# Sixteen selective-scan layers over image and text tokens, followed by expert layers

A Trainium2 kernel in raw Bass, and a series of changes to it. Each change is traced through the code, then its result is given.

`run_layers` treats 16 sequences times 16 layers as 256 units, and every engine runs its own step for the same u; together they finish unit u - 1 and work on units u, u + 1, u + 2 and u + 3 at once, and on the squares of u + 4. For each of the 16 steps s, called states below (each covers four states of 32 channels in each tile), the scalar engine writes the decay, the GpSimd engine writes `dbu`, and the vector engine scans into a ring of eight `h` slots and multiplies by the broadcast C rows. The tensor engine folds those products into `y_ps`, which `ve_gate` reads once per unit. The sync engine stores `dt` and `dtu` to DRAM and loads them back replicated. Counting semaphores order all of this: `reached` adds a bias of 32 that `raise_counts` supplies, and `wait` uses plain counts.

## The inputs

The reference program's inputs, by name, type and shape:

~~~text
x: float32 [16, 224, 224, 3]
txt: float32 [16, 128, 192]
L0_tok_W: float32 [3840, 192]
L0_tok_b: float32 [192]
L0_attn_in_proj_w: float32 [16, 768, 192]
L0_attn_conv_w: float32 [16, 384, 1, 4]
L0_attn_conv_b: float32 [16, 384]
L0_attn_x_proj_w: float32 [16, 80, 384]
L0_attn_dt_proj_w: float32 [16, 384, 48]
L0_attn_dt_proj_b: float32 [16, 384]
L0_attn_A_log: float32 [16, 384, 16]
L0_attn_D: float32 [16, 384]
L0_attn_out_proj_w: float32 [16, 192, 384]
L0_attn_norm_w: float32 [16, 192]
L0_attn_final_norm_w: float32 [192]
L0_ffn_gate_weight: float32 [16, 192]
L0_ffn_Wg: float32 [16, 768, 192]
L0_ffn_Wu: float32 [16, 768, 192]
L0_ffn_Wd: float32 [16, 192, 768]
L0_ffn_Ws_g: float32 [384, 192]
L0_ffn_Ws_u: float32 [384, 192]
L0_ffn_Ws_d: float32 [192, 384]
~~~

## The kernel

This version passes the check below. Parts that the changes do not touch are left out, as marked.

~~~python
from contextlib import ExitStack
import numpy as np
import concourse.bass as bass
from concourse import mybir
ALU = mybir.AluOpType
ACT = mybir.ActivationFunctionType
F32 = mybir.dt.float32
BF16 = mybir.dt.bfloat16
F16 = mybir.dt.float16
I32 = mybir.dt.int32
U32 = mybir.dt.uint32
B = 16
IMG, P, C_IN = 224, 16, 3
G = IMG // P
HP = P // 2
PATCHES = G * G
TXT = 128
L = PATCHES + TXT
T = B * L
H = 192
HC = H // 2
I, N, R, KC, NL = 384, 16, 48, 4, 16
IT = I // 128
XROWS = 112
RB = R + 1
NQ = 4
UNITS = B * NL
BANK = 512
YW = IT * L // 2
NR = 4
RING = 8
DRING = 4
EPS = 1e-5
HALF_ULP = 2.0 ** -24
E_N = 16
CAP = -(-T // E_N * 2)
FE, FS = 768, 384
EF, SF = FE // 128, FS // 128
CH = 8
CW = T // CH
TS = 108
TPL = L // TS
TPC = CW // TS
SL = CAP // TS
assert CAP == CW == TPC * TS and L == TPL * TS and CAP == SL * TS and CAP == 2 * L
BIAS = 32
def wait(eng, s, value):
    if not isinstance(value, int) or value > 0:
        eng.wait_ge(s, value)
def after(eng, s, value):
    if not isinstance(value, int) or value > 0:
        eng.wait_ge(s, value + 1)
def start_counts(eng, *sems):
    for s in sems:
        eng.sem_inc(s, 1)
def reached(eng, s, count):
    if not isinstance(count, int) or count > 0:
        eng.wait_ge(s, count + BIAS)
def raise_counts(eng, *sems):
    for s in sems:
        eng.sem_inc(s, BIAS)
def embed(nc, cst, x_T, ins, raw_tables):
# ... lines 63 to 76 left out
    NX = 2 * n_in
# ... lines 78 to 89 left out
    with ExitStack() as ctx:
        def sb(name, shape, dt=F32):
            return ctx.enter_context(nc.sbuf_tensor(name, shape, dt))
        def sem(name):
            return ctx.enter_context(nc.semaphore(name))
# ... lines 95 to 98 left out
        acc = ctx.enter_context(nc.psum_tensor("tok_acc", [HC, 4, BANK], F32))
# ... lines 100 to 107 left out
        with nc.Block() as block:
            @block.sync
            def _(sp):
                sp.dma_start(w[:, :, :, :].rearrange("p k c d -> p (k c d)"), tok_w).then_inc(s_w, 16)
                sp.dma_start(bias[:, :], tok_b).then_inc(s_w, 16)
                for i, (r, c, at, n, image) in enumerate(chunks):
                    wait(sp, s_mm, 2 * (i - 1))
                    sp.dma_start(x_in[i % 2][:, :, 0:n], patches[:, :, at:at + n]).then_inc(s_x[i % 2], 16)
                for c in range(2):
# ... lines 117 to 120 left out
            def _(dve):
# ... lines 122 to 126 left out
                for q in range(4):
# ... lines 128 to 132 left out
                    for out, a, b in ((3, w[:, 0, 2 * q:2 * q + 2, :], k_of(keep_h, keep_w)),
# ... lines 134 to 136 left out
                                      (0, v(0), k_of(oh, ow))):
                        wait(dve, s_v, done)
                        dve.tensor_tensor(v(out), a, b, ALU.add).then_inc(s_v, 1)
                        done += 1
            @block.tensor
            def _(pe):
                pe.wait_ge(s_v, 20)
                for i, (r, c, at, n, image) in enumerate(chunks):
                    pe.wait_ge(s_x[i % 2], 16 * (i // 2 + 1))
                    for half in range(2):
                        wait(pe, s_ev, 2 * i + half - 3)
                        for kc in range(8):
                            hy, hx = kc // 4, kc // 2 % 2
# ... lines 150 to 156 left out
            def _(act):
# ... lines 158 to 167 left out
                for i, (r, c, at, n, image) in enumerate(chunks):
                    for half in range(2):
# ... lines 170 to 174 left out
                        elif "b" in shape:
                            src = src.rearrange("p (b c) -> p b c", **shape)
                        act.activation(out, src, ACT.Identity, bias=bias[:, half:half + 1]).then_inc(s_ev, 1)
def first_norm(nc, cst, x_T, h_rows):
    with ExitStack() as ctx:
        sq = ctx.enter_context(nc.sbuf_tensor("ln_sq", [HC, 2, L], F32))
        rs = ctx.enter_context(nc.sbuf_tensor("ln_rs", [HC, L], F32))
        ps = ctx.enter_context(nc.psum_tensor("ln_ps", [HC, 2, BANK], F32))
        s_st = ctx.enter_context(nc.semaphore("s_ln_store"))
        s_mean = ctx.enter_context(nc.semaphore("s_ln_mean"))
        s_cen = ctx.enter_context(nc.semaphore("s_ln_centred"))
        s_sq = ctx.enter_context(nc.semaphore("s_ln_squares"))
        s_var = ctx.enter_context(nc.semaphore("s_ln_var"))
        s_rs = ctx.enter_context(nc.semaphore("s_ln_rs"))
        s_out = ctx.enter_context(nc.semaphore("s_ln_out"))
# ... lines 190 to 192 left out
            def _(sp):
                sp.dma_start(h_rows, x_T[:, :, :].rearrange("p c t -> p (c t)")).then_inc(s_st, 16)
                sp.wait_ge(s_st, 16)
            def tokens(b):
                return slice(b * L, b * L + L) if isinstance(b, int) else bass.ds(b * L, L)
            def all_sequences(eng, step):
                step(-1, scale=False)
                with eng.Fori(0, B - 1) as b:
                    step(b)
                step(B - 1, centre=False)
# ... lines 203 to 249 left out
MAIN_SET = "exp_and_others"
LOG_SET = "natural_log"
FREED = 2 + RING + 1 + 1 + 2 + 1 + 1
def run_layers(nc, cst, x_T, params, weights, b_rows, dt_rows, dtu_rows):
    ident, ones96, sel_c, fold = cst["ident"], cst["ones96"], cst["sel_c"], cst["fold"]
    with ExitStack() as ctx:
        def sb(name, shape, dt=F32):
            return ctx.enter_context(nc.sbuf_tensor(name, shape, dt))
        def sem(name):
            return ctx.enter_context(nc.semaphore(name))
# ... lines 260 to 283 left out
        dtu = sb("dtu", [128, IT, L])
        dt_rep = sb("dt_rep", [128, NR, IT, L])
        dtu_rep = sb("dtu_rep", [128, NR, IT, L])
        y_gated = sb("y_gated", [128, IT, L])
        b_rep = sb("b_rep", [128, NQ, L])
        dbu = [sb(f"dbu{i}", [128, IT, L]) for i in range(DRING)]
        h = [sb(f"h{i}", [128, IT, L]) for i in range(RING)]
        ps = ctx.enter_context(nc.psum_tensor("ps", [128, 8, BANK], F32))
        ps_flat = ps[:, :, :].rearrange("p b c -> p (b c)")
# ... lines 293 to 300 left out
        s_cbc = sem("s_cbc")
        s_prod = sem("s_prod")
        s_sum = sem("s_sum")
        s_skip = sem("s_skip")
        s_gate = sem("s_gate")
# ... lines 306 to 332 left out
        s_bst = sem("s_bst")
        s_bq = [sem(f"s_bq{q}") for q in range(NQ)]
        s_dst = [sem("s_dst_dt"), sem("s_dst_dtu")]
        s_dtr = [sem(f"s_dtr{r}") for r in range(NR)]
        s_dur = [sem(f"s_dur{r}") for r in range(NR)]
        s_held = sem("s_held")
        s_go = sem("s_go")
        s_wu, s_wx, s_wz, s_wo, s_wc, s_wd = (sem("s_wu"), sem("s_wx"), sem("s_wz"), sem("s_wo"), sem("s_wc"),
                                              sem("s_wd"))
        def cols(unit):
            if isinstance(unit, int):
                return slice(unit % B * L, unit % B * L + L)
            return bass.ds(unit % B * L, L)
        def layer(unit):
            return (unit if not isinstance(unit, int) else max(unit, 0)) // B
        def pick(table, width, unit):
            la = layer(unit) % NL
            return table[:, la * width:(la + 1) * width] if isinstance(la, int) else table[:, bass.ds(la * width, width)]
        def te_bcast(pe, u, par, q):
            if q == 0:
                reached(pe, s_cq, u + 1)
            reached(pe, s_prod, 16 * u + 4 * q + 1)
            pe.matmul(c_ps, sel_c[64:80, q, :], c_rows[par][64:80, :], start=True, stop=True).then_inc(s_cbc, 1)
        def te_sum(pe, u, m):
            reached(pe, s_prod, 16 * u + 2 * m + 3)
            if m == 0:
                reached(pe, s_gate, u + 1)
            for half in range(2):
                for s in (2 * m, 2 * m + 1):
                    r = s % NR
                    src = h[s % RING][:, :, :].rearrange("p i t -> p (i t)")
                    mm = pe.matmul(y_ps[32 * r:32 * r + 32, half, :], fold[:, :], src[:, half * YW:(half + 1) * YW],
                                   start=(m in (0, 1)), stop=(m % 8 in (6, 7)))
            mm.then_inc(s_sum, 1)
        SKIPS = ((0, 0, 0, L), (1, 0, L, YW), (1, 1, 0, 2 * L - YW), (2, 1, 2 * L - YW, YW))
        def te_skip(pe, u, par, i):
            it, half, lo, hi = SKIPS[i]
            if i == 0:
                reached(pe, s_ua, u + 1)
                wait(pe, s_wd, 16 * (layer(u) + 1))
            at = half * YW + lo - it * L
            mm = pe.matmul(y_ps[:, half, lo:hi], w_d[:, it, :], u_act[par][:, it, at:at + hi - lo],
                           start=False, stop=False)
            if i == len(SKIPS) - 1:
                mm.then_inc(s_skip, 1)
        def te_z(pe, p, par, it):
            if it == 0:
                wait(pe, s_wz, 16 * (layer(p) + 1))
                reached(pe, s_lnss, p + 3)
            else:
# ... lines 383 to 387 left out
        def te_out(pe, u, half, lone=False):
            if half == 0:
                reached(pe, s_gate, u + 1)
                wait(pe, s_wo, 16 * ((u + B - 1) // B + 1))
                if lone:
                    reached(pe, s_dtev, 3 * u + 6)
                else:
                    reached(pe, s_zev, 3 * (u + 1) + 3)
            else:
                reached(pe, s_oev, 2 * u + 1)
            pe.matmul(pj[0:HC, :], ident[0:HC, 0:HC], x_T[:, half, cols(u + B - 1)], start=True, stop=False)
            for it in range(IT):
                mm = pe.matmul(pj[0:HC, :], w_o[:, it, half * HC:(half + 1) * HC], y_gated[:, it, :],
                               start=False, stop=(it == IT - 1))
            mm.then_inc(s_out, 1)
        def te_u(pe, k, par, it, scan, b1):
            if it == 0:
                reached(pe, s_xn, k + 1)
                wait(pe, s_wu, 16 * (layer(k) + 1))
                if scan:
                    reached(pe, s_oev, 2 * k - 2)
                elif b1:
# ... lines 410 to 418 left out
        def te_conv(pe, k, it):
            if it == 0:
                wait(pe, s_wc, 16 * (layer(k) + 1))
                reached(pe, s_ur, 3 * k + 3)
            else:
# ... lines 424 to 428 left out
        def te_ss(pe, j, b1):
            reached(pe, s_sq, j + 1)
            if b1:
                reached(pe, s_dtev, 3 * (j - 2) + 3)
            else:
                reached(pe, s_lnss, j)
            for c in range(2):
                mm = pe.matmul(pj[0:HC, :], ones96[:, :], sq[:, c, :], start=(c == 0), stop=(c == 1))
            mm.then_inc(s_ss, 1)
        def te_xp(pe, k, par):
            reached(pe, s_cvev, 3 * k + 3)
            reached(pe, s_ua, k + 1)
            wait(pe, s_wx, 32 * (layer(k) + 1))
            for it in range(IT):
                mm = pe.matmul(pj[0:XROWS, :], w_x[:, it, :], u_act[par][:, it, :], start=(it == 0), stop=(it == IT - 1))
            mm.then_inc(s_xp, 1)
        def te_dt(pe, k, it):
            if it == 0:
                reached(pe, s_xpev, k + 1)
            else:
                reached(pe, s_dtev, 3 * k + it)
            pe.matmul(pj, w_dt[:, it * 128:it * 128 + 128], xp_rows[0:RB, :], start=True, stop=True).then_inc(s_dtp, 1)
        def tensor_step(pe, u, par, scan=True, a1=True, b1=True):
            p, k, j = u + 1, u + 2, u + 3
            for n in range(N):
                if scan and n % 4 == 1:
                    te_bcast(pe, u, par, n // 4)
                if scan and n % 2 == 1:
                    te_sum(pe, u, n // 2 - 1)
                if n == 0:
                    te_ss(pe, j, b1)
                if n in (1, 2, 3) and b1:
                    te_z(pe, p, 1 - par, n - 1)
                if n in (8, 9) and scan:
                    te_skip(pe, u, par, 2 * n - 16)
                    te_skip(pe, u, par, 2 * n - 15)
                if n in (4, 5) and scan:
                    te_out(pe, u, n - 4)
                if n in (6, 7, 8) and a1:
                    te_u(pe, k, par, n - 6, scan, b1)
                if n in (9, 10, 11) and a1:
                    te_conv(pe, k, n - 9)
                if n == 12 and a1:
                    te_xp(pe, k, par)
                if n in (13, 14, 15) and a1:
                    te_dt(pe, k, n - 13)
        def se_decay(act, u, s):
            if s == 0:
                reached(act, s_pA, u + 1)
            if s < NR:
                wait(act, s_dtr[s], 16 * (u + 1))
            reached(act, s_scan, 16 * u + s - 1)
            for it in range(IT):
                ins = act.activation(decay[s % 2][:, it * L + 1:(it + 1) * L], dt_rep[:, s % NR, it, 1:L], ACT.Exp,
                                     scale=A_cur[:, it * N + s:it * N + s + 1])
            ins.then_inc(s_exp, 1)
        def se_copy_A(act, u):
            reached(act, s_exp, 16 * u)
            act.copy(A_cur[:, :], pick(A_all, IT * N, u)).then_inc(s_pA, 1)
        def se_copy_cb(act, k):
            reached(act, s_cvev, 3 * k)
            act.copy(cb_cur[:, :], pick(cb_all, IT, k)).then_inc(s_pB, 1)
        def se_copy_nw(act, j):
            reached(act, s_xw, j)
            act.copy(nw_cur[:, :], pick(nw_all, 2, j)).then_inc(s_pN, 1)
        def se_z(act, p, it):
            reached(act, s_z, 3 * p + it + 1)
            if it == 0:
                reached(act, s_za, p)
            act.copy(z_pre[:, it, :], pj).then_inc(s_zev, 1)
        def se_out(act, u, half):
            reached(act, s_out, 2 * u + half + 1)
            act.sem_inc(s_held, 1)
            act.copy(x_T[:, half, cols(u + B - 1)], pj[0:HC, :]).then_inc(s_oev, 1)
        def se_ur(act, k, it):
            reached(act, s_u, 3 * k + it + 1)
            if it == 0:
                reached(act, s_cv, 3 * k)
            act.copy(u_raw[:, it, KC - 1:], pj).then_inc(s_ur, 1)
        def se_conv(act, k, it):
            reached(act, s_cv, 3 * k + it + 1)
            if it == 0:
                reached(act, s_pB, k + 1)
                reached(act, s_ua, k)
            act.activation(u_pre[:, it, :], pj, ACT.Identity, bias=cb_cur[:, it:it + 1]).then_inc(s_cvev, 1)
# ... lines 514 to 522 left out
        def se_sq(act, j):
            reached(act, s_ss, j)
            act.sem_inc(s_held, 1)
            act.activation(sq[:, :, :], x_T[:, :, cols(j)], ACT.Square).then_inc(s_sq, 1)
        def se_log_ss(act, j):
            reached(act, s_ss, j + 1)
            reached(act, s_xn, j)
            act.activation(rstd[:, :], pj[0:HC, :], ACT.Ln, bias=cst["eps"][0:HC, 0:1], scale=1.0 / H).then_inc(s_lnss, 1)
        def se_rstd(act, j):
            reached(act, s_lnss, j + 1)
            act.activation(rstd[:, :], rstd[:, :], ACT.Exp, scale=-0.5).then_inc(s_rstd, 1)
        def se_weighted_x(act, j, par):
            reached(act, s_pN, j + 1)
            reached(act, s_z, 3 * (j - 1))
            act.sem_inc(s_held, 1)
            for c in range(2):
                ins = act.activation(x_norm[par][:, c, :], x_T[:, c, cols(j)], ACT.Copy, scale=nw_cur[:, c:c + 1])
            ins.then_inc(s_xw, 1)
        def se_xp(act, k):
            reached(act, s_xp, k + 1)
            wait(act, s_bst, 16 * k)
            act.activation(xp_rows[:, :], pj[0:XROWS, :], ACT.Identity, bias=ident[0:XROWS, R:R + 1]).then_inc(s_xpev, 1)
        def se_dt(act, k, it):
            reached(act, s_dtp, 3 * k + it + 1)
            if it == 0:
                reached(act, s_sp, 3 * k)
                wait(act, s_dst[0], 16 * k)
                wait(act, s_dst[1], 16 * k)
            act.activation(exp_x[:, it, :], pj, ACT.Abs)
            act.activation(dt[:, it, :], pj, ACT.Relu).then_inc(s_dtev, 1)
        def se_softplus(act, p, step):
            if step == 0:
                reached(act, s_dtev, 3 * p + 3)
                act.activation(exp_x[:, :, :], exp_x[:, :, :], ACT.Exp, scale=-1.0).then_inc(s_sp, 1)
            elif step == 1:
                reached(act, s_sp, 3 * p + 1)
                wait(act, s_dst[1], 16 * p)
                act.activation(dtu[:, :, :], exp_x[:, :, :], ACT.Ln, bias=cst["one"][:, 0:1]).then_inc(s_sp, 1)
            else:
                reached(act, s_d1, p)
                act.activation(one_e[:, :, :], exp_x[:, :, :], ACT.Identity, bias=cst["one"][:, 0:1]).then_inc(s_sp, 1)
        def se_c_rows(act, p, par):
            reached(act, s_xpev, p + 1)
            reached(act, s_cbc, 4 * p - 4)
            act.copy(c_rows[par][64:80, :], xp_rows[64:80, :]).then_inc(s_cq, 1)
        def scalar_step(act, u, par, scan=True, a1=True, b1=True):
            p, k, j = u + 1, u + 2, u + 3
            other = 1 - par
            if scan:
                se_copy_A(act, u)
            for n in range(N):
                if scan:
                    se_decay(act, u, n)
                if n in (0, 1) and b1:
                    se_dt(act, p, n + 1)
                if n == 1 and b1:
                    se_softplus(act, p, 0)
                if n == 2:
# ... lines 581 to 585 left out
                if n == 3:
                    se_rstd(act, j)
                    se_copy_nw(act, j)
                if n == 3 and b1:
                    se_softplus(act, p, 2)
                    se_c_rows(act, p, other)
                if n in (3, 4, 5) and b1:
                    se_z(act, p, n - 3)
                if n == 5 and a1:
                    se_copy_cb(act, k)
                if n == 6:
                    se_weighted_x(act, j, other)
                if n in (6, 7) and scan:
                    se_out(act, u, n - 6)
                if n in (8, 9, 10) and a1:
                    se_ur(act, k, n - 8)
                if n == 11:
                    se_sq(act, j + 1)
                if n in (11, 12, 13) and a1:
                    se_conv(act, k, n - 11)
                if n == 13 and a1:
                    se_silu(act, k, par, b1)
                if n == 14 and a1:
                    se_xp(act, k)
                if n == 15 and a1:
                    se_dt(act, k, 0)
        def ve_scan(dve, u, s):
            reached(dve, s_exp, 16 * u + s + 1)
            reached(dve, s_dbu, 16 * u + s + 1)
            if s % 2 == 0:
                reached(dve, s_sum, 8 * u + s // 2 - 1)
            dve.tensor_tensor_scan(h[s % RING][:, :, :].rearrange("p i t -> p (i t)"), decay[s % 2],
                                   dbu[s % DRING][:, :, :].rearrange("p i t -> p (i t)"),
                                   0.0, ALU.mult, ALU.add).then_inc(s_scan, 1)
        def ve_product(dve, u, s):
            if s % 4 == 0:
                reached(dve, s_cbc, 4 * u + s // 4 + 1)
            reached(dve, s_scan, 16 * u + s + 1)
            dve.tensor_tensor(h[s % RING][:, :, :], h[s % RING][:, :, :],
                              c_ps.unsqueeze(1).broadcast_to([128, IT, L]), ALU.mult).then_inc(s_prod, 1)
        def ve_gate(dve, u, par):
            reached(dve, s_sum, 8 * u + 2)
            reached(dve, s_za, u)
            reached(dve, s_out, 2 * u)
            dve.tensor_tensor(y_gated[:, :, :].rearrange("p i t -> p (i t)").rearrange("p (a b) -> p a b", a=2),
                              y_ps, z_act[par][:, :, :].rearrange("p i t -> p (i t)").rearrange("p (a b) -> p a b", a=2),
                              ALU.mult).then_inc(s_gate, 1)
        def ve_log_error(dve, p):
            reached(dve, s_sp, 3 * p + 3)
            dve.scalar_tensor_tensor(out=dtu[:, :, :], in0=one_e[:, :, :], scalar=-1.0, in1=dtu[:, :, :],
                                     op0=ALU.add, op1=ALU.subtract).then_inc(s_d1, 1)
        def vector_step(dve, u, par, scan=True, a1=True, b1=True):
            p = u + 1
            other = 1 - par
            for n in range(N):
                if scan:
                    ve_scan(dve, u, n)
                    ve_product(dve, u, n - 1)
                if n == 2 and scan:
                    ve_gate(dve, u, other)
                if n == 4 and b1:
                    ve_log_error(dve, p)
        def ge_dbu(pool, u, s):
            q, r = s // NR, s % NR
            if s < NR:
                wait(pool, s_dur[r], 16 * (u + 1))
            if r == 0:
                wait(pool, s_bq[q], 16 * (u + 1))
            reached(pool, s_scan, 16 * u + s + 1 - DRING)
            pool.tensor_tensor(dbu[s % DRING][:, :, :], dtu_rep[:, r, :, :],
                               b_rep[:, q, :].unsqueeze(1).broadcast_to([128, IT, L]), ALU.mult).then_inc(s_dbu, 1)
        def ge_x_norm(pool, j, par):
            reached(pool, s_rstd, j + 1)
            reached(pool, s_xw, j + 1)
            pool.tensor_tensor(x_norm[par][:, :, :], x_norm[par][:, :, :],
                               rstd[:, :].unsqueeze(1).broadcast_to([HC, 2, L]), ALU.mult).then_inc(s_xn, 1)
        def ge_dt(pool, p, par, step):
            if step == 0:
                reached(pool, s_sp, 3 * p + 1)
                pool.tensor_tensor(dt[:, :, :], dt[:, :, :], exp_x[:, :, :], ALU.add).then_inc(s_dt, 1)
            elif step == 1:
                reached(pool, s_dt, 3 * p + 1)
                reached(pool, s_d1, p + 1)
                pool.tensor_tensor(dt[:, :, :], dt[:, :, :], dtu[:, :, :], ALU.subtract).then_inc(s_dt, 1)
            else:
                reached(pool, s_dt, 3 * p + 2)
                reached(pool, s_ua, p + 1)
                pool.tensor_tensor(dtu[:, :, :], dt[:, :, :], u_act[par][:, :, :], ALU.mult).then_inc(s_dt, 1)
        def gpsimd_step(pool, u, par, scan=True, a1=True, b1=True):
            p = u + 1
            for n in range(N):
                if scan:
                    ge_dbu(pool, u, n)
                if n == 5 and b1:
                    ge_dt(pool, p, 1 - par, 0)
                if n == 7 and b1:
                    ge_dt(pool, p, 1 - par, 1)
                    ge_dt(pool, p, 1 - par, 2)
                if n == 10:
                    ge_x_norm(pool, u + 3, 1 - par)
        def sp_store_b(sp, k, par):
            reached(sp, s_xpev, k + 1)
            for q in range(NQ):
                wait(sp, s_bq[q], 16 * (k - 1))
            sp.dma_start(b_rows[par], xp_rows[96:112, :]).then_inc(s_bst, 16)
        def sp_load_b(sp, u, par, q):
            reached(sp, s_dbu, 16 * u + 4 * (q + 1))
            sp.sem_inc(s_go, 1)
            wait(sp, s_bst, 16 * (u + 2))
            sp.dma_start(b_rep[:, q, :], b_rows[1 - par, 4 * q:4 * q + 4, :].unsqueeze(1).broadcast_to([4, 32, L])
                         ).then_inc(s_bq[q], 16)
        def sp_store_dt(sp, p, which):
            reached(sp, s_dt, 3 * p + 2 + which)
            sp.sem_inc(s_go, 1)
            for s in (s_dur if which else s_dtr):
                wait(sp, s, 16 * p)
            src, rows = ((dt, dt_rows), (dtu, dtu_rows))[which]
            sp.dma_start(rows, src[:, :, :].rearrange("p i t -> p (i t)")).then_inc(s_dst[which], 16)
        def sp_load_dt(sp, u, r):
            reached(sp, s_exp, 16 * u + 12 + r + 1)
            sp.sem_inc(s_go, 1)
            wait(sp, s_dst[0], 16 * (u + 2))
            sp.dma_start(dt_rep[:, r, :, :].rearrange("p i t -> p (i t)"),
                         dt_rows[32 * r:32 * r + 32, :].unsqueeze(0).broadcast_to([4, 32, IT * L])).then_inc(s_dtr[r], 16)
        def sp_load_dtu(sp, u, r):
            reached(sp, s_dbu, 16 * u + 12 + r + 1)
            sp.sem_inc(s_go, 1)
            wait(sp, s_dst[1], 16 * (u + 2))
            sp.dma_start(dtu_rep[:, r, :, :].rearrange("p i t -> p (i t)"),
                         dtu_rows[32 * r:32 * r + 32, :].unsqueeze(0).broadcast_to([4, 32, IT * L])).then_inc(s_dur[r], 16)
        def sync_step(sp, u, par, scan=True, a1=True, b1=True, reload=None):
            p = u + 1
            for q in range(NQ):
                if b1 and q < 3:
                    sp_load_b(sp, u, par, q)
                if b1 and q == 1:
                    sp_store_dt(sp, p, 0)
                    sp_store_dt(sp, p, 1)
                if reload and q < 2:
                    reload(q)
            if b1:
                for r in range(NR):
                    sp_load_dtu(sp, u, r)
                sp_load_b(sp, u, par, 3)
# ... lines 730 to 741 left out
        def at(weight, rows, la):
            return weight[la * rows:(la + 1) * rows] if isinstance(la, int) else weight[bass.ds(la * rows, rows)]
        def load_wu(sp, la):
            sp.dma_start(w_u[:, :, :].rearrange("p a b -> p (a b)"), at(weights["u"], HC, la)).then_inc(s_wu, 16)
        def load_wc(sp, la):
            sp.dma_start(w_cv[:, :, :].rearrange("p a b -> p (a b)"), at(weights["cv"], 128, la)).then_inc(s_wc, 16)
        def load_wd(sp, la):
            sp.dma_start(w_d[:, :, :].rearrange("p a b -> p (a b)"), at(weights["d"], 128, la)).then_inc(s_wd, 16)
        def load_wx(sp, la):
            sp.dma_start(w_x[:, :, :].rearrange("p a b -> p (a b)"), at(weights["x"], 128, la)).then_inc(s_wx, 16)
            sp.dma_start(w_dt[:, :], at(weights["dt"], RB, la)).then_inc(s_wx, 16)
        def load_wz(sp, la):
            sp.dma_start(w_z[:, :, :].rearrange("p a b -> p (a b)"), at(weights["z"], HC, la)).then_inc(s_wz, 16)
        def load_wo(sp, la):
            sp.dma_start(w_o[:, :, :].rearrange("p a b -> p (a b)"), at(weights["o"], 128, la)).then_inc(s_wo, 16)
        def early(step, eng):
            step(eng, -3, 1, scan=False, a1=False, b1=False)
            step(eng, -2, 0, scan=False, b1=False)
            step(eng, -1, 1, scan=False)
        def all_units(step, eng):
            early(step, eng)
            with eng.Fori(0, UNITS // 2) as pair:
                for par in range(2):
                    step(eng, 2 * pair + par, par)
        with nc.Block() as block:
            @block.sync
            def _(sp):
# ... lines 769 to 775 left out
                with sp.Fori(0, NL) as la:
                    first = B * la
                    def reload_o(q):
                        if q == 2:
                            reached(sp, s_out, 2 * first + 2)
                            sp.sem_inc(s_go, 1)
                            load_wo(sp, la)
                    def reload_u(q):
                        if q == 1:
                            reached(sp, s_u, 3 * (first + B))
                            sp.sem_inc(s_go, 1)
                            load_wu(sp, (la + 1) % NL)
                        if q == 2:
                            reached(sp, s_cv, 3 * (first + B))
                            sp.sem_inc(s_go, 1)
                            load_wc(sp, (la + 1) % NL)
                        if q == 3:
                            reached(sp, s_dtp, 3 * (first + B))
                            sp.sem_inc(s_go, 1)
                            load_wx(sp, (la + 1) % NL)
                    def reload_z(q):
                        if q == 0:
                            reached(sp, s_z, 3 * (first + B))
                            sp.sem_inc(s_go, 1)
                            load_wz(sp, (la + 1) % NL)
                    def reload_d(q):
                        if q == 1:
                            reached(sp, s_skip, first + B)
                            sp.sem_inc(s_go, 1)
                            load_wd(sp, (la + 1) % NL)
                    sync_step(sp, first, 0, reload=reload_o)
# ... lines 807 to 814 left out
                sp.wait_ge(s_bst, 16 * (UNITS + 2))
                for s in s_bq + s_dtr + s_dur + s_dst:
                    sp.wait_ge(s, 16 * (UNITS + 1))
                sp.wait_ge(s_wu, 16 * (NL + 1))
                sp.wait_ge(s_wc, 16 * (NL + 1))
                sp.wait_ge(s_wx, 32 * (NL + 1))
                sp.wait_ge(s_wz, 16 * (NL + 1))
                sp.wait_ge(s_wd, 16 * (NL + 1))
                sp.wait_ge(s_wo, 16 * (NL + 1))
            @block.tensor
            def _(pe):
                raise_counts(pe, s_skip, s_cbc, s_sum, s_u, s_cv, s_out, s_ss, s_xp, s_dtp, s_z)
                pe.wait_ge(s_free, FREED)
                for half in range(2):
                    pe.matmul(y_ps[:, half, :], ident[:, :], h[0][:, :, :].rearrange("p i t -> p (i t)")[:, 0:YW],
                              start=True, stop=False)
                te_sum(pe, 0, -2)
                all_units(tensor_step, pe)
                te_sum(pe, UNITS, -1)
                te_out(pe, UNITS, 0, lone=True)
                te_out(pe, UNITS, 1, lone=True)
            @block.scalar
            def _(act):
                raise_counts(act, s_xw, s_exp, s_pA, s_pB, s_pN, s_ur, s_cvev, s_ua, s_za, s_xpev, s_dtev, s_sp,
                             s_cq, s_oev, s_sq, s_lnss, s_rstd, s_zev)
                act.preload_act_table_set(MAIN_SET)
                act.wait_ge(s_free, FREED)
                se_sq(act, 0)
                all_units(scalar_step, act)
# ... lines 844 to 848 left out
            def _(dve):
                raise_counts(dve, s_scan, s_prod, s_gate, s_d1)
                for d in decay:
                    dve.memset(d, 0.0).then_inc(s_free, 1)
                for i in range(RING):
                    dve.memset(h[i][:, :, :], 0.0).then_inc(s_free, 1)
                dve.memset(c_ps, 0.0).then_inc(s_free, 1)
# ... lines 856 to 869 left out
def shared_expert(nc, cst, x_T, h_rows, ins, n_rows, score_rows, out):
    ident, ones96 = cst["ident"], cst["ones96"]
    with ExitStack() as ctx:
        def sb(name, shape, dt=F32):
            return ctx.enter_context(nc.sbuf_tensor(name, shape, dt))
        def sem(name):
            return ctx.enter_context(nc.semaphore(name))
# ... lines 877 to 893 left out
        ps = ctx.enter_context(nc.psum_tensor("f_ps", [128, 8, BANK], F32))
# ... lines 895 to 898 left out
        s_h = [sem("f_h0"), sem("f_h1")]
        s_sum = sem("f_sum")
        s_ln = sem("f_ln")
        s_sq = sem("f_sqd")
# ... lines 903 to 914 left out
        s_ost = [sem("f_ost0"), sem("f_ost1")]
        s_go = sem("f_go")
        def all_sequences(eng, step):
            step(-1, 1, back=False)
            with eng.Fori(0, B // 2 - 1) as pair:
                for i in range(2):
                    step(2 * pair + i, i)
            step(B - 2, 0)
            step(B - 1, 1, front=False)
        def tokens(b):
            return slice(b * L, b * L + L) if isinstance(b, int) else bass.ds(b * L, L)
        with nc.Block() as block:
            @block.sync
            def _(sp):
# ... lines 929 to 931 left out
                def load_residual(f, i):
                    after(sp, s_v, 8 * (f - 1))
                    sp.sem_inc(s_go, 1)
                    sp.dma_start(res[i][:, :, :], h_rows.rearrange("p (c t) -> p c t", c=2)[:, :, tokens(f)]
                                 ).then_inc(s_h[i], 16)
                def step(b, i, front=True, back=True):
                    f = b + 1
                    if back and not (isinstance(b, int) and b + 2 >= B):
                        load_residual(b + 2, i)
                    if front:
                        after(sp, s_sc, 2 * f + 2)
                        sp.sem_inc(s_go, 1)
                        sp.dma_start(score_rows[:, tokens(f)], sc[:, :]).then_inc(s_scst, 16)
                    if back:
                        after(sp, s_cp, 6 * b + 6)
                        sp.sem_inc(s_go, 1)
                        sp.dma_start(n_rows[tokens(b), :].rearrange("(s p) d -> p s d", p=TS), n_tok[i][:, :, :]).then_inc(s_nst[i], 16)
                        after(sp, s_o, 3 * b + 3)
# ... lines 950 to 959 left out
            def _(pe):
                def total(src, ready, count):
                    after(pe, ready, count)
                    for c in range(2):
                        mm = pe.matmul(p_sum, ones96[:, :], src[:, c, :], start=(c == 0), stop=(c == 1))
                    mm.then_inc(s_sum, 1)
                def gate_up(b, i, it):
                    after(pe, s_act, 6 * b + 2 * it)
# ... lines 968 to 1012 left out
                def inverse_root(b, n):
                    after(act, s_sum, 3 * b + (1 if n == 0 else 3))
                    after(act, s_v, 8 * b + (0 if n == 0 else 6))
                    act.activation(rs[:, :], p_sum, ACT.Ln, bias=cst["eps"][0:HC, 0:1], scale=1.0 / H).then_inc(s_ln, 1)
                    after(act, s_ln, 4 * b + 2 * n + 1)
                    act.activation(rs[:, :], rs[:, :], ACT.Exp, scale=-0.5).then_inc(s_ln, 1)
                def tanh(b, i, it):
                    j = (i + it) % 2
                    after(act, s_gu, 3 * b + it + 1)
                    after(act, s_act, 6 * b + 2 * it)
                    act.activation(tg[j][:, :], p_g[j], ACT.Tanh, scale=0.5).then_inc(s_t, 1)
# ... lines 1024 to 1053 left out
                def gated(b, i, it):
                    j = (i + it) % 2
                    after(dve, s_t, 3 * b + it + 1)
                    dve.scalar_tensor_tensor(out=gg[j][:, :], in0=tg[j][:, :], scalar=1.0, in1=p_g[j],
                                             op0=ALU.add, op1=ALU.mult).then_inc(s_act, 1)
                    after(dve, s_act, 6 * b + 2 * it + 3)
                    dve.tensor_tensor(av[:, it, :], gg[j][:, :], p_u[j], ALU.mult).then_inc(s_act, 1)
# ... lines 1061 to 1105 left out
def choose_tokens(nc, cst, ins, score_rows, index, weight):
    ident = cst["ident"]
    with ExitStack() as ctx:
        def sb(name, shape, dt=F32):
            return ctx.enter_context(nc.sbuf_tensor(name, shape, dt))
        def sem(name):
            return ctx.enter_context(nc.semaphore(name))
# ... lines 1113 to 1135 left out
        NO = 4
        hot = [sb(f"c_hot{i}", [TS, CAP], BF16) for i in range(NO)]
        lists = sb("c_lists", [5, CAP])
        ps = ctx.enter_context(nc.psum_tensor("c_ps", [128, 8, BANK], F32))
# ... lines 1140 to 1154 left out
        with nc.Block() as block:
            @block.sync
            def _(sp):
                sp.dma_start(s[:, :], score_rows.rearrange("e (c j) -> (e c) j", c=CH)).then_inc(s_in, 16)
                for dst, name in ((same[:, :], "same"), (before[:, :], "before"), (iota[:, :], "iota"),
                                  (number[:, :, :].rearrange("p a b -> p (a b)"), "number"), (comb[:, :], "comb")):
                    sp.dma_start(dst, ins[name]).then_inc(s_in, 16)
                sp.wait_ge(s_in, 96)
# ... lines 1163 to 1183 left out
                def done(ins):
                    n[0] += 1
                    ins.then_inc(s_v, 1)
                    dve.wait_ge(s_v, n[0])
# ... lines 1188 to 1220 left out
            def _(pe):
# ... lines 1222 to 1234 left out
                for j in range(2 * TPC):
                    src = (pos, s)[j // TPC]
                    wait(pe, s_tc, j - 1)
                    pe.transpose(ps[0:TS, 4 + j % 2, 0:128], src[:, j % TPC * TS:(j % TPC + 1) * TS], ident[:, :]).then_inc(s_tp, 1)
                pe.wait_ge(s_tc, 12)
                with pe.Fori(0, E_N // 2) as pair:
# ... lines 1241 to 1277 left out
def experts(nc, cst, ins, n_rows, index, weight, out):
    ident = cst["ident"]
    with ExitStack() as ctx:
        def sb(name, shape, dt=F32):
            return ctx.enter_context(nc.sbuf_tensor(name, shape, dt))
        def sem(name):
            return ctx.enter_context(nc.semaphore(name))
# ... lines 1285 to 1295 left out
        ps = ctx.enter_context(nc.psum_tensor("e_ps", [128, 8, BANK], F32))
# ... lines 1297 to 1310 left out
        GU = 2 * EF
        def pairs(eng, body):
            with eng.Fori(0, E_N // 2) as pair:
                for i in range(2):
                    body(2 * pair + i, i, pair)
        with nc.Block() as block:
            @block.sync
            def _(sp):
                def body(e, i, pair):
                    after(sp, s_dn, SL * e)
                    sp.sem_inc(s_go, 1)
                    for dst, name, n in ((w_g, "we_g", HC), (w_u, "we_u", HC), (w_d, "we_d", 128)):
                        sp.dma_start(dst[i][:, :, :].rearrange("p a b -> p (a b)"), ins[name][bass.ds(e * n, n)]).then_inc(s_w[i], 16)
# ... lines 1324 to 1327 left out
            def _(pool):
# ... lines 1329 to 1336 left out
                def landed(e):
                    wait(pool, s_add, 16 * SL * e)
                    pool.sem_inc(s_old, 1)
                def scatter(e, i):
                    wait(pool, s_add, 16 * SL * e)
                    for t in range(SL):
                        after(pool, s_y, SL * e + t + 1 + SL)
# ... lines 1344 to 1347 left out
                def pair_of_experts(pair):
                    for i in range(2):
                        landed(2 * pair + i)
                        gather(2 * pair + i + 1, 1 - i)
                        scatter(2 * pair + i, i)
# ... lines 1353 to 1440 left out
def program(nc, ins, out):
    h_rows = nc.dram_tensor("h_rows", (HC, 2 * T), F32, kind="Internal").ap()
    b_rows = nc.dram_tensor("b_rows", (2, N, L), F32, kind="Internal").ap()
    dt_rows = nc.dram_tensor("dt_rows", (128, IT * L), F32, kind="Internal").ap()
    dtu_rows = nc.dram_tensor("dtu_rows", (128, IT * L), F32, kind="Internal").ap()
    n_rows = nc.dram_tensor("n_rows", (T, H), F32, kind="Internal").ap()
    score_rows = nc.dram_tensor("score_rows", (E_N, T), F32, kind="Internal").ap()
    with ExitStack() as ctx:
        def sb(name, shape, dt=F32):
            return ctx.enter_context(nc.sbuf_tensor(name, shape, dt))
# ... lines 1451 to 1455 left out
        with ExitStack() as stream:
            x_T = stream.enter_context(nc.sbuf_tensor("x_T", [HC, 2, T], F32))
            with ExitStack() as scoped:
                tables = {name: scoped.enter_context(nc.sbuf_tensor("tab" + name, [rows, NL * width], F32))
# ... lines 1460 to 1470 left out
def halves(w):
    *lead, _, n = w.shape
    return np.moveaxis(w.reshape(*lead, 2, HC, n), -3, -2).reshape(*lead, HC, 2 * n)
def lay_out(a):
# ... lines 1475 to 1484 left out
    def channels(w):
        return w.reshape(NL, IT, 128, -1).transpose(2, 0, 3, 1).reshape(128, -1)
    conv = a["L0_attn_conv_w"].reshape(NL, I, KC)
    tab_A = a["L0_attn_A_log"].reshape(NL, IT, NR, 32, NQ, 4).transpose(5, 3, 0, 1, 4, 2).reshape(128, -1)
    def on_diagonal(w):
        k = w.shape[2]
        tiles = np.zeros((NL, 128, IT, k, 128), w.dtype)
        rows = np.arange(128)
        tiles[:, rows, :, :, rows] = w.reshape(NL, IT, 128, k).transpose(2, 0, 1, 3)
        return tiles
# ... lines 1495 to 1498 left out
    def k_tiles(w):
        *lead, k, n = w.shape
        return np.moveaxis(w.reshape(*lead, k // 128, 128, n), -3, -2).reshape(*lead, 128, k // 128 * n)
# ... lines 1502 to 1510 left out
    return {
# ... lines 1512 to 1527 left out
        "ident": np.eye(128, dtype=f32), "sel_c": sel.reshape(N, NQ * 128), "fold": np.tile(np.eye(32, dtype=f32), (4, 1)),
# ... lines 1529 to 1532 left out
def kernel(**inputs):
# ... lines 1534 to 1537 left out
    ins = {k: nc.dram_tensor("in_" + k, v.shape, mybir.dt.from_np(v.dtype), kind="ExternalInput").ap()
           for k, v in arrays.items()}
    out = nc.dram_tensor("out_rows", (T, H), F32, kind="ExternalOutput").ap()
# ... lines 1541 to 1544 left out
~~~

## The check

Each version is built for the chip and then run in the instruction-level simulator with its race detector on. The run must end, and the outputs must be finite and agree with the reference within bounds. A version can fail by a data race (a PSUM bank conflict among them), a semaphore race, a deadlock, NaN or inf, wrong values, a read of memory that it has not written, or a refusal by the build. The simulator fills memory that was never written with NaN and refuses most reads of bytes that still belong to an earlier tile.

## Change 1, to the kernel above

~~~diff
--- before.py
+++ after.py
@@ -696,7 +696,6 @@
                          ).then_inc(s_bq[q], 16)
         def sp_store_dt(sp, p, which):
             reached(sp, s_dt, 3 * p + 2 + which)
-            sp.sem_inc(s_go, 1)
             for s in (s_dur if which else s_dtr):
                 wait(sp, s, 16 * p)
             src, rows = ((dt, dt_rows), (dtu, dtu_rows))[which]
~~~

The change removes the `s_go` increment that stood between the `s_dt` wait and the `s_dtr` or `s_dur` waits in `sp_store_dt`. Two things are to be checked: whether the consecutive waits hold each store until `ge_dt` has written `dt` or `dtu` and earlier loads have finished reading `dt_rows` or `dtu_rows`, and whether no other wait depends on the number of `s_go` increments.

`ge_dt` raises `s_dt` three times for each p: after the add into `dt`, after the subtract into `dt`, and after the product into `dtu`. `sp_store_dt` awaits `3 * p + 2 + which`, so the `dt` store needs the second increment and the `dtu` store the third. Each earlier step's load adds 16 to its own `s_dtr[r]` or `s_dur[r]`, and `wait(sp, s, 16 * p)` asks for p such loads in each of four slots. The Trainium skill, on its page "DMA: Bandwidth & Descriptors", says that a semaphore wait happens on the issuing sequencer before dispatch. All five waits therefore pass before `dma_start`, and four of them already stood back to back.

In `sp_load_b`, `sp_load_dt`, `sp_load_dtu` and the reloads, `sp.sem_inc(s_go, 1)` is an increment by the sync engine on its own stream, after a `reached`. The loads of the stored rows await `s_dst[0]` and `s_dst[1]` at `16 * (u + 2)`, which the stores raise. No printed line awaits `s_go`, so the removed increment carried no data order.

Verdict: it passes the check.

Result: the version passed the check.

## Change 2, on top of change 1

~~~diff
--- before.py
+++ after.py
@@ -453,8 +453,10 @@
             for n in range(N):
                 if scan and n % 4 == 1:
                     te_bcast(pe, u, par, n // 4)
-                if scan and n % 2 == 1:
-                    te_sum(pe, u, n // 2 - 1)
+                if scan and n == 1:
+                    te_sum(pe, u, -1)
+                if scan and n in (6, 10, 14):
+                    te_sum(pe, u, n // 4 - 1)
                 if n == 0:
                     te_ss(pe, j, b1)
                 if n in (1, 2, 3) and b1:
@@ -624,7 +626,7 @@
             dve.tensor_tensor(h[s % RING][:, :, :], h[s % RING][:, :, :],
                               c_ps.unsqueeze(1).broadcast_to([128, IT, L]), ALU.mult).then_inc(s_prod, 1)
         def ve_gate(dve, u, par):
-            reached(dve, s_sum, 8 * u + 2)
+            reached(dve, s_sum, 4 * u + 1)
             reached(dve, s_za, u)
             reached(dve, s_out, 2 * u)
             dve.tensor_tensor(y_gated[:, :, :].rearrange("p i t -> p (i t)").rearrange("p (a b) -> p a b", a=2),
~~~

The change makes `tensor_step` call `te_sum` at n = 1, 6, 10 and 14 instead of every odd n, and lowers the `s_sum` count in `ve_gate` to `4 * u + 1`. Two things are to be checked: whether the `te_sum` calls of each unit add all sixteen states into `y_ps`, and whether `s_sum` reaches the `8 * u + s // 2 - 1` that `ve_scan` awaits.

`te_sum` still folds only the states `(2 * m, 2 * m + 1)`. The four calls pass m = -1, 0, 1 and 2, so a unit folds its states 0 to 5, the next unit's first call folds 14 and 15, and states 6 to 13 never reach `y_ps`. On `s_sum`, the opening `te_sum(pe, 0, -2)` leaves 1 and unit 0 leaves 2, 3, 4 and 5. `ve_scan` at s = 14 awaits 6, which only unit 1's call at n = 1 can supply, and that call awaits the product of state 15. Both places fail, the second as a deadlock no later than s = 14.

`ve_gate` runs sooner, at n = 2 of unit 0. It now awaits 1, which the opening call already gave. The call with m = -1 at n = 1 writes `y_ps` from `h[6]` and `h[7]` and leaves 2. The vector engine has awaited `te_bcast` through `s_cbc`, but that matmul stands in front of this `te_sum`. The gate's read is unordered against a write to the same bank and quadrant, which the Trainium skill's page "PSUM — Partial Sum Buffer" lists as a collision.

Verdict: it fails with a data race.

Result: the version failed with a data race.

~~~text
PsumBankConflict: PSUM bank conflict (core 0): DVE READ(ps) and the earlier PE WRITE(ps) both use PSUM bank 4, partitions 64-95, and nothing orders them: the earlier instruction is PE instruction #390 and engine DVE is only synchronized with PE instructions through #389. Two engines may not access one 2048-byte PSUM bank within the same 32-partition quadrant at the same time, reads included and whether or not their bytes overlap (here partitions 64-95 on PE and 0-127 on DVE): the bank is one single-ported RAM per partition and the hardware does not arbitrate. On trn2 the NEFF runs to completion and NRT reports TRAINIUM_NC_ERROR_TYPE_PSUM_COLLISION (NRT_EXEC_COMPLETED_WITH_ERR, code 1004), a colliding read can return corrupted data and a colliding Activation or DVE write is mostly dropped; measured for every pairing of a PE write, an Activation read or write and a DVE read or write in one block, clean across quadrants and across banks. Order the two with a semaphore wait, or put them on different banks. (neuron-cc's scheduler fences such pairs, in a pass concourse does not run; Tile serializes the accesses to each PSUM bank.)
[cut]
~~~

## Change 3, to the kernel above

~~~diff
--- before.py
+++ after.py
@@ -353,16 +353,15 @@
                 reached(pe, s_cq, u + 1)
             reached(pe, s_prod, 16 * u + 4 * q + 1)
             pe.matmul(c_ps, sel_c[64:80, q, :], c_rows[par][64:80, :], start=True, stop=True).then_inc(s_cbc, 1)
-        def te_sum(pe, u, m):
-            reached(pe, s_prod, 16 * u + 2 * m + 3)
-            if m == 0:
+        def te_sum(pe, u, q):
+            reached(pe, s_prod, 16 * u + 4 * q + 5)
+            if q == 0:
                 reached(pe, s_gate, u + 1)
             for half in range(2):
-                for s in (2 * m, 2 * m + 1):
-                    r = s % NR
-                    src = h[s % RING][:, :, :].rearrange("p i t -> p (i t)")
+                for r in range(NR):
+                    src = h[(4 * q + r) % RING][:, :, :].rearrange("p i t -> p (i t)")
                     mm = pe.matmul(y_ps[32 * r:32 * r + 32, half, :], fold[:, :], src[:, half * YW:(half + 1) * YW],
-                                   start=(m in (0, 1)), stop=(m % 8 in (6, 7)))
+                                   start=(q == 0), stop=(q % NQ == NQ - 1))
             mm.then_inc(s_sum, 1)
         SKIPS = ((0, 0, 0, L), (1, 0, L, YW), (1, 1, 0, 2 * L - YW), (2, 1, 2 * L - YW, YW))
         def te_skip(pe, u, par, i):
@@ -453,8 +452,10 @@
             for n in range(N):
                 if scan and n % 4 == 1:
                     te_bcast(pe, u, par, n // 4)
-                if scan and n % 2 == 1:
-                    te_sum(pe, u, n // 2 - 1)
+                if scan and n == 1:
+                    te_sum(pe, u, -1)
+                if scan and n in (6, 10, 14):
+                    te_sum(pe, u, n // 4 - 1)
                 if n == 0:
                     te_ss(pe, j, b1)
                 if n in (1, 2, 3) and b1:
@@ -612,8 +613,8 @@
         def ve_scan(dve, u, s):
             reached(dve, s_exp, 16 * u + s + 1)
             reached(dve, s_dbu, 16 * u + s + 1)
-            if s % 2 == 0:
-                reached(dve, s_sum, 8 * u + s // 2 - 1)
+            if s % 4 == 0:
+                reached(dve, s_sum, 4 * u + s // 4 - 1)
             dve.tensor_tensor_scan(h[s % RING][:, :, :].rearrange("p i t -> p (i t)"), decay[s % 2],
                                    dbu[s % DRING][:, :, :].rearrange("p i t -> p (i t)"),
                                    0.0, ALU.mult, ALU.add).then_inc(s_scan, 1)
@@ -624,7 +625,7 @@
             dve.tensor_tensor(h[s % RING][:, :, :], h[s % RING][:, :, :],
                               c_ps.unsqueeze(1).broadcast_to([128, IT, L]), ALU.mult).then_inc(s_prod, 1)
         def ve_gate(dve, u, par):
-            reached(dve, s_sum, 8 * u + 2)
+            reached(dve, s_sum, 4 * u + 1)
             reached(dve, s_za, u)
             reached(dve, s_out, 2 * u)
             dve.tensor_tensor(y_gated[:, :, :].rearrange("p i t -> p (i t)").rearrange("p (a b) -> p a b", a=2),
@@ -828,7 +829,6 @@
                 for half in range(2):
                     pe.matmul(y_ps[:, half, :], ident[:, :], h[0][:, :, :].rearrange("p i t -> p (i t)")[:, 0:YW],
                               start=True, stop=False)
-                te_sum(pe, 0, -2)
                 all_units(tensor_step, pe)
                 te_sum(pe, UNITS, -1)
                 te_out(pe, UNITS, 0, lone=True)
~~~

The change makes `te_sum` fold four states per call, rescales the `s_sum` waits, and drops the opening `te_sum(pe, 0, -2)`. Two things are to be checked: whether the `4 * u + s // 4 - 1` awaited in `ve_scan` covers the `te_sum` that read the `h` slots about to be overwritten, and whether the `4 * u + 1` in `ve_gate` covers the unit's last sum into `y_ps`.

With no opening call, the first increment of `s_sum` comes from q = -1 in unit 0, and `te_sum(pe, u, q)` leaves `4 * u + q + 2`. In unit 0, `ve_scan` at s = 8 writes `h[0]`, because `RING = 8`. It awaits 0 + 2 - 1 = 1, which the call with q = -1 leaves after reading `h[4]` to `h[7]`. The reader of `h[0]` is q = 0 at n = 6, which leaves 2.

The scan's latest other tie to the tensor engine runs through `s_exp`. `se_decay` for s = 8 follows `se_out` at n = 7, which awaits `te_out` at n = 5, still in front of that `te_sum`. At s = 4 the awaited count is 0, but `ve_gate` at n = 2 has already awaited 1 and so covers `h[4]` to `h[7]`. The first uncovered overwrite is `h[0]` at s = 8.

`ve_gate` awaits `4 * u + 1`, which q = -1 leaves after folding the previous unit's states 12 to 15, and q = 0 waits for `s_gate`. That place holds. The scan can still overwrite `h[0]` while the fold reads it.

Verdict: it fails with a data race.

Result: the version failed with a data race.

~~~text
RaceCondition: Single-core race (core 0)
WRITE(h0) without proper synchronization with prior op READ(h0) which is PE instruction #409, but this WRITE is only synchronized with PE instructions through #408.
Prior Instruction I-1827 :  PE Matmult wait:S[s_gate]>=R[PE_tmp_1745] out=[dt.float32@ps_set+2048:[[4096, 32], [1, 486]]] in=[dt.float32@h0_set:[[972, 128], [1, 486]], dt.float32@fold_set:[[32, 128], [1, 32]]] start_tensor_calc=True stop_tensor_calc=False tile_size=(128, 32) tile_position=(0, 0) 
[cut]
~~~

## Change 4, to the kernel above

~~~diff
--- before.py
+++ after.py
@@ -353,16 +353,15 @@
                 reached(pe, s_cq, u + 1)
             reached(pe, s_prod, 16 * u + 4 * q + 1)
             pe.matmul(c_ps, sel_c[64:80, q, :], c_rows[par][64:80, :], start=True, stop=True).then_inc(s_cbc, 1)
-        def te_sum(pe, u, m):
-            reached(pe, s_prod, 16 * u + 2 * m + 3)
-            if m == 0:
+        def te_sum(pe, u, q):
+            reached(pe, s_prod, 16 * u + 4 * q + 5)
+            if q == 0:
                 reached(pe, s_gate, u + 1)
             for half in range(2):
-                for s in (2 * m, 2 * m + 1):
-                    r = s % NR
-                    src = h[s % RING][:, :, :].rearrange("p i t -> p (i t)")
+                for r in range(NR):
+                    src = h[(4 * q + r) % RING][:, :, :].rearrange("p i t -> p (i t)")
                     mm = pe.matmul(y_ps[32 * r:32 * r + 32, half, :], fold[:, :], src[:, half * YW:(half + 1) * YW],
-                                   start=(m in (0, 1)), stop=(m % 8 in (6, 7)))
+                                   start=(q == 0), stop=(q % NQ == NQ - 1))
             mm.then_inc(s_sum, 1)
         SKIPS = ((0, 0, 0, L), (1, 0, L, YW), (1, 1, 0, 2 * L - YW), (2, 1, 2 * L - YW, YW))
         def te_skip(pe, u, par, i):
@@ -453,8 +452,10 @@
             for n in range(N):
                 if scan and n % 4 == 1:
                     te_bcast(pe, u, par, n // 4)
-                if scan and n % 2 == 1:
-                    te_sum(pe, u, n // 2 - 1)
+                if scan and n == 1:
+                    te_sum(pe, u, -1)
+                if scan and n in (6, 10, 14):
+                    te_sum(pe, u, n // 4 - 1)
                 if n == 0:
                     te_ss(pe, j, b1)
                 if n in (1, 2, 3) and b1:
@@ -612,8 +613,8 @@
         def ve_scan(dve, u, s):
             reached(dve, s_exp, 16 * u + s + 1)
             reached(dve, s_dbu, 16 * u + s + 1)
-            if s % 2 == 0:
-                reached(dve, s_sum, 8 * u + s // 2 - 1)
+            if s % 4 == 0:
+                reached(dve, s_sum, 4 * u + s // 4)
             dve.tensor_tensor_scan(h[s % RING][:, :, :].rearrange("p i t -> p (i t)"), decay[s % 2],
                                    dbu[s % DRING][:, :, :].rearrange("p i t -> p (i t)"),
                                    0.0, ALU.mult, ALU.add).then_inc(s_scan, 1)
@@ -624,7 +625,7 @@
             dve.tensor_tensor(h[s % RING][:, :, :], h[s % RING][:, :, :],
                               c_ps.unsqueeze(1).broadcast_to([128, IT, L]), ALU.mult).then_inc(s_prod, 1)
         def ve_gate(dve, u, par):
-            reached(dve, s_sum, 8 * u + 2)
+            reached(dve, s_sum, 4 * u + 1)
             reached(dve, s_za, u)
             reached(dve, s_out, 2 * u)
             dve.tensor_tensor(y_gated[:, :, :].rearrange("p i t -> p (i t)").rearrange("p (a b) -> p a b", a=2),
@@ -828,7 +829,6 @@
                 for half in range(2):
                     pe.matmul(y_ps[:, half, :], ident[:, :], h[0][:, :, :].rearrange("p i t -> p (i t)")[:, 0:YW],
                               start=True, stop=False)
-                te_sum(pe, 0, -2)
                 all_units(tensor_step, pe)
                 te_sum(pe, UNITS, -1)
                 te_out(pe, UNITS, 0, lone=True)
~~~

The change folds four states per `te_sum`, drops the opening `te_sum(pe, 0, -2)`, and has `ve_scan` await `4 * u + s // 4` on every fourth state. Two things are to be checked: whether that `s_sum` count covers the last read of the `h` slots being overwritten, and whether `tensor_step` can reach its `te_sum` calls at n = 6, 10 and 14 without needing the scans that await them.

`te_sum(pe, u, q)` leaves `s_sum` at `4 * u + q + 2`, since unit 0 begins with q = -1. `ve_scan` at s = 0, 4, 8, 12 awaits `4 * u + s // 4`, the count left by q = s // 4 - 2. That call read states s - 8 to s - 5, which are exactly the four slots that this scan and the next three overwrite. For s = 4 it is q = -1, which read `h[4]` to `h[7]`. The first place holds, and `ve_gate` awaits `4 * u + 1`, the count left by q = -1.

At n = 6 the tensor engine awaits `s_prod` at `16 * u + 5`, the product of state 3, and the gate. The vector engine issues both before scan 8, the first to need this sum. At n = 10 it awaits the product of state 7, issued before scan 12; at n = 14 the product of state 11, issued before the next unit's scan 0.

Between them, `te_conv` at n = 9 needs `se_ur` from scalar n = 10, whose decay needs scan 8. `te_xp` at n = 12 needs `se_conv` from scalar n = 13, whose decay needs scan 11. `te_dt` at n = 13 needs `se_xp` from scalar n = 14, whose decay needs scan 12. Those scans need only sums already issued, so no circle closes.

Verdict: it passes the check.

Result: the version passed the check.

## Change 5, on top of change 4

~~~diff
--- before.py
+++ after.py
@@ -671,6 +671,7 @@
             else:
                 reached(pool, s_dt, 3 * p + 2)
                 reached(pool, s_ua, p + 1)
+                wait(pool, s_dst[1], 16 * p)
                 pool.tensor_tensor(dtu[:, :, :], dt[:, :, :], u_act[par][:, :, :], ALU.mult).then_inc(s_dt, 1)
         def gpsimd_step(pool, u, par, scan=True, a1=True, b1=True):
             p = u + 1
@@ -697,7 +698,6 @@
                          ).then_inc(s_bq[q], 16)
         def sp_store_dt(sp, p, which):
             reached(sp, s_dt, 3 * p + 2 + which)
-            sp.sem_inc(s_go, 1)
             for s in (s_dur if which else s_dtr):
                 wait(sp, s, 16 * p)
             src, rows = ((dt, dt_rows), (dtu, dtu_rows))[which]
~~~

The change adds an `s_dst[1]` wait before `ge_dt` writes the product into `dtu`, and removes the `s_go` increment from `sp_store_dt`. Two things are to be checked: whether `s_dst[1]` can reach `16 * p` without needing that same `ge_dt` step, and whether the consecutive waits in `sp_store_dt` hold each store until `ge_dt` has finished writing `dt` or `dtu`.

Each `dtu` store adds 16 to `s_dst[1]`, so `16 * p` means the stores for 0 to p - 1. The last of these awaits `s_dt` at `3 * (p - 1) + 3`, which is 3p, supplied by the GpSimd engine's product step in the previous unit. The step that now waits supplies 3p + 3, so the count does not need it. It also adds no new dependency: this step follows `s_dt` at `3 * p + 2`, which follows `s_d1`, which follows `s_sp` at `3 * p + 3`, and `se_softplus` step 1 behind that already has `wait(act, s_dst[1], 16 * p)`. At p = 0 the wait is skipped.

`sp_store_dt` first awaits `3 * p + 2 + which`. The value 3p + 2 follows the subtract into `dt`, and 3p + 3 follows the product into `dtu`. Then four waits of `16 * p` require that the earlier loads have read the DRAM rows. All stand in front of `dma_start` on the sync engine's single stream, and each must pass whether or not an increment lies between them; no printed line awaits `s_go`. The stored tile is finished when the store is issued.

Verdict: it passes the check.

Result: the version passed the check.

## Change 6, on top of change 4

~~~diff
--- before.py
+++ after.py
@@ -829,6 +829,7 @@
                 for half in range(2):
                     pe.matmul(y_ps[:, half, :], ident[:, :], h[0][:, :, :].rearrange("p i t -> p (i t)")[:, 0:YW],
                               start=True, stop=False)
+                te_sum(pe, 0, -2)
                 all_units(tensor_step, pe)
                 te_sum(pe, UNITS, -1)
                 te_out(pe, UNITS, 0, lone=True)
~~~

The change puts a `te_sum(pe, 0, -2)` call back in front of `all_units` on the tensor engine, adding one increment of `s_sum`. Two things are to be checked: whether the `4 * u + s // 4` awaited in `ve_scan` covers the `te_sum` that read the `h` slots being overwritten, and whether the `4 * u + 1` in `ve_gate` covers the unit's last sum into `y_ps`.

The opening call has u = 0 and q = -2, awaits no product, reads `h[0]` to `h[3]` and brings `s_sum` to 1. Every later `te_sum(pe, u, q)` then leaves `4 * u + q + 3`. In unit 0, `ve_scan` at s = 8 writes `h[0]` and awaits 2, which q = -1 leaves after reading `h[4]` to `h[7]`. The reader of `h[0]`, q = 0, leaves 3. The first place fails at s = 8.

`ve_gate` comes sooner, at n = 2. In unit 0 it awaits 1, which the opening call has already given, while q = -1 at n = 1 folds `h[4]` to `h[7]` into `y_ps` and leaves 2. The vector engine's latest tie to the tensor engine is `s_cbc` for the product of state 0, raised by `te_bcast` just in front of that fold. The awaited `s_za` and `s_out` counts are 0 in unit 0.

The gate's read of `y_ps` and the fold's first matmul, at r = 0, share a bank and quadrant with no order between them. The Trainium skill's page "PSUM — Partial Sum Buffer" says the hardware does not arbitrate such an access.

Verdict: it fails with a data race.

Result: the version failed with a data race.

~~~text
PsumBankConflict: PSUM bank conflict (core 0): DVE READ(ps) and the earlier PE WRITE(ps) both use PSUM bank 4, partitions 0-31, and nothing orders them: the earlier instruction is PE instruction #394 and engine DVE is only synchronized with PE instructions through #393. Two engines may not access one 2048-byte PSUM bank within the same 32-partition quadrant at the same time, reads included and whether or not their bytes overlap (here partitions 0-31 on PE and 0-127 on DVE): the bank is one single-ported RAM per partition and the hardware does not arbitrate. On trn2 the NEFF runs to completion and NRT reports TRAINIUM_NC_ERROR_TYPE_PSUM_COLLISION (NRT_EXEC_COMPLETED_WITH_ERR, code 1004), a colliding read can return corrupted data and a colliding Activation or DVE write is mostly dropped; measured for every pairing of a PE write, an Activation read or write and a DVE read or write in one block, clean across quadrants and across banks. Order the two with a semaphore wait, or put them on different banks. (neuron-cc's scheduler fences such pairs, in a pass concourse does not run; Tile serializes the accesses to each PSUM bank.)
[cut]
~~~

## Change 7, on top of change 5

~~~diff
--- before.py
+++ after.py
@@ -671,7 +671,6 @@
             else:
                 reached(pool, s_dt, 3 * p + 2)
                 reached(pool, s_ua, p + 1)
-                wait(pool, s_dst[1], 16 * p)
                 pool.tensor_tensor(dtu[:, :, :], dt[:, :, :], u_act[par][:, :, :], ALU.mult).then_inc(s_dt, 1)
         def gpsimd_step(pool, u, par, scan=True, a1=True, b1=True):
             p = u + 1
~~~

The change removes the `s_dst[1]` wait that `ge_dt` made before writing the product into `dtu`. Two things are to be checked: whether the `s_dst[1]` wait in `se_softplus`, carried through `s_sp` and `s_d1`, keeps that write behind the previous store of `dtu`, and whether the consecutive waits in `sp_store_dt` hold the next store until `ge_dt` has finished.

`se_softplus` step 1 executes `wait(act, s_dst[1], 16 * p)` before it writes `dtu`, so the p earlier stores of `dtu` have landed by then. The three softplus steps raise `s_sp` once each, and `ve_log_error` awaits `3 * p + 3`, all three. It rewrites `dtu` and raises `s_d1` to p + 1. `ge_dt` step 1 awaits `s_d1` at `p + 1` and raises `s_dt` to 3p + 2, and step 2 awaits `3 * p + 2` before its product into `dtu`. Each link is a semaphore wait, so the product stays behind the previous store without a wait of its own.

For the next store, `sp_store_dt` with `which` = 1 awaits `3 * p + 3`. The only increment that completes that count is the `then_inc(s_dt, 1)` on the product itself. Four waits on `s_dur` at `16 * p` follow, one per replica slot, so the earlier loads have finished with `dtu_rows`. They precede `dma_start` on the same sync stream, and all must pass. The store reads a finished `dtu` and overwrites rows that nobody is still loading.

Verdict: it passes the check.

Result: the version passed the check.

## Change 8, on top of change 4

~~~diff
--- before.py
+++ after.py
@@ -614,7 +614,7 @@
             reached(dve, s_exp, 16 * u + s + 1)
             reached(dve, s_dbu, 16 * u + s + 1)
             if s % 4 == 0:
-                reached(dve, s_sum, 4 * u + s // 4)
+                reached(dve, s_sum, 4 * u + s // 4 - 1)
             dve.tensor_tensor_scan(h[s % RING][:, :, :].rearrange("p i t -> p (i t)"), decay[s % 2],
                                    dbu[s % DRING][:, :, :].rearrange("p i t -> p (i t)"),
                                    0.0, ALU.mult, ALU.add).then_inc(s_scan, 1)
@@ -697,7 +697,6 @@
                          ).then_inc(s_bq[q], 16)
         def sp_store_dt(sp, p, which):
             reached(sp, s_dt, 3 * p + 2 + which)
-            sp.sem_inc(s_go, 1)
             for s in (s_dur if which else s_dtr):
                 wait(sp, s, 16 * p)
             src, rows = ((dt, dt_rows), (dtu, dtu_rows))[which]
~~~

The change lowers the `s_sum` count that `ve_scan` awaits by one, to `4 * u + s // 4 - 1`, and removes the `s_go` increment from `sp_store_dt`. Two things are to be checked: whether the consecutive waits in `sp_store_dt` hold each store until `ge_dt` has written `dt` or `dtu`, and whether the awaited count covers the `te_sum` that read the `h` slots being overwritten.

`sp_store_dt` awaits `s_dt` at `3 * p + 2 + which`. `ge_dt` reaches 3p + 2 with the subtract into `dt` and 3p + 3 with the product into `dtu`. The four waits of `16 * p` follow on the same sync stream in front of `dma_start`, and each has to pass. The stores stay behind their writers without the `s_go` increment.

In the version it starts from, `te_sum(pe, u, q)` leaves `s_sum` at `4 * u + q + 2`. Scan s reuses the slot of state s - 8, folded by q = s // 4 - 2, so safety needs `4 * u + s // 4`. The diff asks for one less. In unit 0, scan 4 asks for 0, but `ve_gate` at n = 2 has already awaited 1, so `h[4]` is safe. Scan 8 asks for 1, while the fold reading `h[0]` to `h[3]`, at n = 6, leaves 2.

Scan 8's `s_exp` wait leads through `se_out` at n = 7 to `te_out` at n = 5, still ahead of that fold. Scan 8 can therefore write `h[0]` before the matmul has read it.

Verdict: it fails with a data race.

Result: the version failed with a data race.

~~~text
RaceCondition: Single-core race (core 0)
WRITE(h0) without proper synchronization with prior op READ(h0) which is PE instruction #409, but this WRITE is only synchronized with PE instructions through #408.
Prior Instruction I-1809 :  PE Matmult wait:S[s_gate]>=R[PE_tmp_1727] out=[dt.float32@ps_set+2048:[[4096, 32], [1, 486]]] in=[dt.float32@h0_set:[[972, 128], [1, 486]], dt.float32@fold_set:[[32, 128], [1, 32]]] start_tensor_calc=True stop_tensor_calc=False tile_size=(128, 32) tile_position=(0, 0) 
[cut]
~~~

## Change 9, on top of change 4

~~~diff
--- before.py
+++ after.py
@@ -452,10 +452,8 @@
             for n in range(N):
                 if scan and n % 4 == 1:
                     te_bcast(pe, u, par, n // 4)
-                if scan and n == 1:
-                    te_sum(pe, u, -1)
-                if scan and n in (6, 10, 14):
-                    te_sum(pe, u, n // 4 - 1)
+                if scan and n % 2 == 1:
+                    te_sum(pe, u, n // 2 - 1)
                 if n == 0:
                     te_ss(pe, j, b1)
                 if n in (1, 2, 3) and b1:
@@ -548,7 +546,6 @@
             if it == 0:
                 reached(act, s_sp, 3 * k)
                 wait(act, s_dst[0], 16 * k)
-                wait(act, s_dst[1], 16 * k)
             act.activation(exp_x[:, it, :], pj, ACT.Abs)
             act.activation(dt[:, it, :], pj, ACT.Relu).then_inc(s_dtev, 1)
         def se_softplus(act, p, step):
@@ -613,8 +610,8 @@
         def ve_scan(dve, u, s):
             reached(dve, s_exp, 16 * u + s + 1)
             reached(dve, s_dbu, 16 * u + s + 1)
-            if s % 4 == 0:
-                reached(dve, s_sum, 4 * u + s // 4)
+            if s % 2 == 0:
+                reached(dve, s_sum, 8 * u + s // 2 - 1)
             dve.tensor_tensor_scan(h[s % RING][:, :, :].rearrange("p i t -> p (i t)"), decay[s % 2],
                                    dbu[s % DRING][:, :, :].rearrange("p i t -> p (i t)"),
                                    0.0, ALU.mult, ALU.add).then_inc(s_scan, 1)
@@ -625,7 +622,7 @@
             dve.tensor_tensor(h[s % RING][:, :, :], h[s % RING][:, :, :],
                               c_ps.unsqueeze(1).broadcast_to([128, IT, L]), ALU.mult).then_inc(s_prod, 1)
         def ve_gate(dve, u, par):
-            reached(dve, s_sum, 4 * u + 1)
+            reached(dve, s_sum, 8 * u + 2)
             reached(dve, s_za, u)
             reached(dve, s_out, 2 * u)
             dve.tensor_tensor(y_gated[:, :, :].rearrange("p i t -> p (i t)").rearrange("p (a b) -> p a b", a=2),
@@ -829,6 +826,7 @@
                 for half in range(2):
                     pe.matmul(y_ps[:, half, :], ident[:, :], h[0][:, :, :].rearrange("p i t -> p (i t)")[:, 0:YW],
                               start=True, stop=False)
+                te_sum(pe, 0, -2)
                 all_units(tensor_step, pe)
                 te_sum(pe, UNITS, -1)
                 te_out(pe, UNITS, 0, lone=True)
~~~

The change calls the four-state `te_sum` at every odd n, restores the opening call and the eight-per-unit `s_sum` counts, and drops the `s_dst[1]` wait from `se_dt`. Two things are to be checked: whether `dtu` stays unwritten until its previous store has finished, and whether each `s_prod` count that `te_sum` awaits can be reached before the tensor engine's later work is needed.

`se_softplus` step 1 keeps its own `wait(act, s_dst[1], 16 * p)` before it writes `dtu`, so `dtu` stays untouched until its previous store has landed. That place holds.

In unit 0, n = 5 now calls `te_sum` with q = 1, which awaits `s_prod` 9, the product of state 7. That product follows scan 8, which needs the decay of s = 8. On the scalar engine, that decay follows `se_out` at n = 7, which awaits `te_out` of n = 5, queued behind the waiting `te_sum`. This circle is a second fault, in unit 0.

The prologue step with u = -1 runs earlier and has p = 0, k = 1. There `ge_dt` step 2 reads `dt` for its product and raises `s_dt` to 3. At n = 15 of the same step, `se_dt` for k = 1 overwrites `dt`. Its remaining waits are `s_dtp`, `s_sp` at 3 and `s_dst[0]` at 16, and the `dt` store behind the last needs only `s_dt` 2, from step 1. The removed wait on `s_dst[1]` at 16 needed the `dtu` store, hence `s_dt` 3. The Relu write can now overtake the product's read of `dt`.

Verdict: it fails with a data race.

Result: the version failed with a data race.

~~~text
RaceCondition: Single-core race (core 0)
WRITE(dt) without proper synchronization with prior op READ(dt) which is Pool instruction #14, but this WRITE is only synchronized with Pool instructions through #13.
Prior Instruction I-3362 :  PL TensorTensor wait:S[s_ua]>=33 out=[dt.float32@dtu_set:[[972, 128], [1, 972]]] in=[dt.float32@dt_set:[[972, 128], [1, 972]], dt.float32@u_act0_set:[[972, 128], [1, 972]]] op=AluOpType.mult  update:S[s_dt]++1
Current Instruction I-2375 : ACT Activation out=[dt.float32@dt_set:[[972, 128], [1, 324]]] in=[dt.float32@ps_set+3584:[[4096, 128], [1, 324]], 0, 1, 0] func=ActivationFunctionType.Relu  update:S[s_dtev]++1
~~~
